# A change to a kernel

A Trainium2 kernel in Tile for eight cores. Each change is traced through the code before it is run; then its result is given, and at the end why.

## The inputs

From the reference program:

~~~python
kernel_name = 'mk_macaron_d1_jaxref_r8_359144'
~~~

The reference program's inputs, by name, type and shape, before any split over the cores:

~~~text
L0_attn_x: bfloat16 [2, 1024, 128]
L0_attn_Wq: bfloat16 [16, 128, 64]
L0_attn_Wk: bfloat16 [16, 128, 64]
L0_attn_Wv: bfloat16 [16, 128, 64]
L0_attn_Wo: bfloat16 [1024, 128]
L0_attn_gamma: bfloat16 [128]
L0_attn_beta: bfloat16 [128]
L0_ffn_shared_w1: bfloat16 [512, 128]
L0_ffn_shared_b1: bfloat16 [512]
L0_ffn_shared_w2: bfloat16 [128, 512]
L0_ffn_shared_b2: bfloat16 [128]
L0_ffn_router_w: bfloat16 [8, 128]
L0_ffn_router_b: bfloat16 [8]
L0_ffn_spec_w1: bfloat16 [8, 512, 128]
L0_ffn_spec_b1: bfloat16 [8, 512]
L0_ffn_spec_w2: bfloat16 [8, 128, 512]
L0_ffn_spec_b2: bfloat16 [8, 128]
~~~

## The kernel

This version passes the check below.

~~~python
from contextlib import ExitStack
from concourse import mybir, bass
F32 = mybir.dt.float32
BF = mybir.dt.bfloat16
U32 = mybir.dt.uint32
AF = mybir.ActivationFunctionType
OP = mybir.AluOpType
ENG = mybir.EngineType
GROUPS = [list(range(8))]
ALL = ("core_a", "core_b", "hbm")
def input_shard_spec():
    return {
        "L0_attn_x": (None, ALL, None),
        "L0_attn_Wq": (ALL, None, None),
        "L0_attn_Wk": (ALL, None, None),
        "L0_attn_Wv": (ALL, None, None),
        "L0_attn_Wo": (ALL, None),
    }
def kernel(tc, ins, outs):
    nc = tc.nc
    PS = bass.MemoryType.PSUM
    with (
        tc.tile_pool(name="const", bufs=1) as cp,
        tc.tile_pool(name="hbuf", bufs=7) as hp,
        tc.tile_pool(name="pbuf", bufs=4) as pp,
        tc.tile_pool(name="ps", bufs=2, space=PS) as ps_s,
        tc.tile_pool(name="pw", bufs=2, space=PS) as ps_w,
        tc.tile_pool(name="po", bufs=2, space=PS) as ps_o,
        tc.manual_schedule(engines={ENG.PE, ENG.Activation, ENG.DVE, ENG.Pool, ENG.SP}),
    ):
        Kernel(nc, tc, ins, outs, cp, hp, pp, ps_s, ps_w, ps_o).run()
class Kernel:
    def __init__(self, nc, tc, ins, outs, cp, hp, pp, ps_s, ps_w, ps_o):
        self.nc, self.tc, self.ins, self.out = nc, tc, ins, outs[0]
        self.cp, self.hp, self.pp, self.ps_s, self.ps_w, self.ps_o = cp, hp, pp, ps_s, ps_w, ps_o
        self.uid = 0
    def T(self, shape, dt, name):
        self.uid += 1
        return self.cp.tile(shape, dt, name=f"{name}_{self.uid}")
    def loads(self):
        nc, ins, T = self.nc, self.ins, self.T
        self.x0 = T([128, 2, 128], BF, "x0")
        nc.sync.dma_start(out=self.x0[:], in_=ins["L0_attn_x"].rearrange("b p d -> p b d"))
        w1_s, w2_s = ins["L0_ffn_shared_w1"], ins["L0_ffn_shared_w2"]
        w1_e, w2_e = ins["L0_ffn_spec_w1"], ins["L0_ffn_spec_w2"]
        self.w1raw, self.w2 = [None] * 9, [None] * 9
        def tr1(lo, hi):
            t = T([128, (hi - lo) * 512], BF, "w1T")
            src = w1_s[:, :] if lo == 0 else w1_e[lo - 1 : hi - 1].rearrange("e f d -> (e f) d")
            nc.sync.dma_start_transpose(out=t[:], in_=src)
            for e in range(lo, hi):
                self.w1raw[e] = t[:, (e - lo) * 512 : (e - lo + 1) * 512]
        def tr2(lo, hi):
            t = T([128, 4, (hi - lo) * 128], BF, "w2T")
            src = w2_s[:, :] if lo == 0 else w2_e[lo - 1 : hi - 1].rearrange("e d f -> (e d) f")
            nc.sync.dma_start_transpose(out=t[:], in_=src)
            for e in range(lo, hi):
                self.w2[e] = t[:, :, (e - lo) * 128 : (e - lo + 1) * 128]
        self.w1p = T([128, 9, 512], BF, "w1p")
        self.rw = T([8, 128], BF, "rw")
        self.rb = T([8, 1], BF, "rb")
        self.zero = T([128, 512], BF, "zero")
        nc.vector.memset(self.zero[:], 0.0)
        self.b2 = T([128, 128], BF, "b2")
        nc.vector.memset(self.b2[:], 0.0)
        nc.scalar.dma_start(out=self.rw[:], in_=ins["L0_ffn_router_w"][:, :])
        nc.scalar.dma_start(out=self.rb[:], in_=ins["L0_ffn_router_b"].rearrange("(e o) -> e o", o=1))
        for lo in (1, 3, 5, 7):
            tr1(lo, lo + 2)
        tr2(1, 5)
        tr1(0, 1)
        tr2(5, 9)
        tr2(0, 1)
        self.wq, self.wk, self.wv = (T([128, 2, 64], BF, n) for n in ("wq", "wk", "wv"))
        self.wo = T([128, 128], BF, "wo")
        nc.sync.dma_start(out=self.wq[:], in_=ins["L0_attn_Wq"].rearrange("h d e -> d h e"))
        nc.sync.dma_start(out=self.wk[:], in_=ins["L0_attn_Wk"].rearrange("h d e -> d h e"))
        nc.sync.dma_start(out=self.wv[:], in_=ins["L0_attn_Wv"].rearrange("h d e -> d h e"))
        nc.sync.dma_start(out=self.wo[:], in_=ins["L0_attn_Wo"][:, :])
        self.gam, self.bet = T([128, 128], BF, "gam"), T([128, 128], BF, "bet")
        nc.sync.dma_start(out=self.gam[:], in_=ins["L0_attn_gamma"].rearrange("(o d) -> o d", o=1).to_broadcast([128, 128]))
        nc.sync.dma_start(out=self.bet[:], in_=ins["L0_attn_beta"].rearrange("(o d) -> o d", o=1).to_broadcast([128, 128]))
    def consts(self):
        nc, ins, T = self.nc, self.ins, self.T
        self.ident = T([128, 128], BF, "ident")
        nc.vector.memset(self.ident[:], 0.0)
        self.amat = T([128, 128], BF, "amat")
        nc.vector.memset(self.amat[:], 0.0)
        self.mhalf = T([128, 2], F32, "mhalf")
        nc.vector.memset(self.mhalf[:], -0.5)
        self.vaug = [T([128, 8, 2, 65], BF, f"vaug{b}") for b in range(2)]
        self.xnb = [T([128, 128], BF, f"xnb{b}") for b in range(2)]
        self.combp = [T([128, 128], BF, f"combp{b}") for b in range(2)]
        for b in range(2):
            nc.vector.memset(self.xnb[b][:, 127:128], 1.0)
            nc.vector.memset(self.combp[b][:], 0.0)
            nc.vector.memset(self.combp[b][:, 8:9], 1.0)
        i = self.ident[:]
        a = self.amat[:]
        nc.gpsimd.affine_select(out=a, in_=a, pattern=[[0, 128]], compare_op=OP.not_equal, fill=-1.0, base=-127, channel_multiplier=1)
        nc.gpsimd.affine_select(out=a, in_=a, pattern=[[-1, 128]], compare_op=OP.not_equal, fill=1.0, base=0, channel_multiplier=1)
        nc.gpsimd.affine_select(out=i, in_=i, pattern=[[-1, 128]], compare_op=OP.not_equal, fill=1.0, base=0, channel_multiplier=1)
        nc.gpsimd.dma_start(out=self.w1p[127:128, 0, :], in_=ins["L0_ffn_shared_b1"].rearrange("(o f) -> o f", o=1))
        nc.gpsimd.dma_start(out=self.w1p[127:128, 1:9, :], in_=ins["L0_ffn_spec_b1"].rearrange("(o e) f -> o e f", o=1))
        self.iota8 = T([128, 2, 2, 8], F32, "iota8")
        nc.gpsimd.iota(self.iota8[:], pattern=[[0, 4], [1, 8]], base=0, channel_multiplier=0, allow_small_or_imprecise_dtypes=True)
        for b in range(2):
            nc.vector.memset(self.vaug[b][:, :, :, 64:65], 1.0)
        warm = T([128, 1], F32, "warm")
        nc.scalar.activation(warm[:], self.mhalf[:, 0:1], AF.Gelu_apprx_tanh)
    def router(self):
        nc, ins, T = self.nc, self.ins, self.T
        rwf, r127 = T([8, 128], F32, "rwf"), T([8, 1], F32, "r127")
        nc.gpsimd.tensor_copy(r127[:], self.rw[:, 127:128])
        nc.gpsimd.tensor_scalar(rwf[:], self.rw[:], r127[:], None, op0=OP.subtract)
        nc.gpsimd.tensor_copy(rwf[:, 127:128], self.rb[:])
        rhl = T([8, 2, 128], BF, "rhl")
        nc.gpsimd.tensor_copy(rhl[:, 0, :], rwf[:])
        nc.gpsimd.tensor_tensor(rhl[:, 1, :], rwf[:], rhl[:, 0, :], op=OP.subtract)
        nc.gpsimd.dma_start(out=self.b2[0:8, :], in_=ins["L0_ffn_spec_b2"][:, :])
        nc.gpsimd.dma_start(out=self.b2[8:9, :], in_=ins["L0_ffn_shared_b2"].rearrange("(o d) -> o d", o=1))
        self.rhl = rhl
    def router_T(self):
        nc, T, rhl = self.nc, self.T, self.rhl
        prt = self.ps_w.tile([128, 2, 8], BF, name="prt", tag="w")
        for k in range(2):
            nc.tensor.transpose(prt[:, k, :], rhl[:, k, :], self.ident[0:8, 0:8])
        self.rT = T([128, 2, 8], BF, "rT")
        nc.vector.tensor_copy(self.rT[:], prt[:])
    def rstd(self, srcs, eps):
        nc, T = self.nc, self.T
        n = len(srcs)
        mv = T([128, n, 2], F32, "mv")
        for i, s in enumerate(srcs):
            st = T([128, 6], F32, "st")
            nc.vector.bn_stats(st[:], s)
            nc.vector.bn_aggr(mv[:, i, :], st[:])
        rs = T([128, n], F32, "rs")
        ve = T([128, n], F32, "ve")
        nc.vector.tensor_scalar_add(ve[:], mv[:, :, 1], eps)
        nc.gpsimd.tensor_tensor(rs[:], ve[:], self.mhalf[:, 0:n], op=OP.pow)
        return [(mv[:, i, 0:1], rs[:, i : i + 1]) for i in range(n)]
    def normal(self, out, src, m):
        self.nc.vector.tensor_scalar(out, src, m[0], m[1], op0=OP.subtract, op1=OP.mult)
    def transposed(self, src, out):
        pt = self.ps_w.tile([128, 128], BF, name="pt", tag="w")
        self.nc.tensor.transpose(pt[:], src, self.ident[:])
        self.nc.vector.tensor_copy(out, pt[:])
    def logits(self, xnT, n):
        nc, T = self.nc, self.T
        pl = self.ps_w.tile([128, n, 8], F32, name="pl", tag="w")
        m8, ix = T([128, n, 8], F32, "m8"), T([128, n, 8], U32, "ix")
        for i in range(n):
            for k in range(2):
                nc.tensor.matmul(pl[:, i, :], lhsT=xnT[i][:], rhs=self.rT[:, k, :], start=(k == 0), stop=(k == 1))
        lg = T([128, n, 8], F32, "lg")
        nc.vector.tensor_copy(lg[:], pl[:])
        for i in range(n):
            nc.vector.max(m8[:, i, :], lg[:, i, :])
            nc.vector.max_index(ix[:, i, :], m8[:, i, :], lg[:, i, :])
        ixf, df = T([128, n, 2], F32, "ixf"), T([128, n], F32, "df")
        nc.vector.tensor_tensor(df[:], m8[:, :, 0], m8[:, :, 1], op=OP.subtract)
        nc.vector.tensor_copy(ixf[:], ix[:, :, 0:2])
        eq = T([128, n, 2, 8], F32, "eq")
        wide = ixf[:].rearrange("p n (k o) -> p n k o", o=1).to_broadcast([128, n, 2, 8])
        nc.vector.tensor_tensor(eq[:], self.iota8[:, 0:n], wide, op=OP.is_equal)
        return df, eq
    def gate_weights(self, df, eq, n, halves, by_exp):
        nc, T = self.nc, self.T
        th, gw = T([128, n], F32, "th"), T([128, n, 2], F32, "gw")
        if by_exp:
            e1 = T([128, n], F32, "e1")
            nc.scalar.activation(th[:], df[:], AF.Exp, scale=-1.0)
            nc.vector.tensor_scalar(e1[:], th[:], 2.0, 2.0, op0=OP.mult, op1=OP.add)
            nc.vector.reciprocal(gw[:, :, 0], e1[:])
            nc.vector.tensor_tensor(gw[:, :, 1], gw[:, :, 0], th[:], op=OP.mult)
        else:
            nc.scalar.activation(th[:], df[:], AF.Tanh, scale=0.5)
            nc.vector.tensor_scalar(gw[:, :, 0], th[:], 0.25, 0.25, op0=OP.mult, op1=OP.add)
            nc.vector.tensor_scalar(gw[:, :, 1], th[:], -0.25, 0.25, op0=OP.mult, op1=OP.add)
        comb = T([128, n, 8], F32, "comb")
        cTs = {}
        wide = gw[:].rearrange("p n (k o) -> p n k o", o=1).to_broadcast([128, n, 2, 8])
        nc.vector.tensor_tensor(eq[:], eq[:], wide, op=OP.mult)
        nc.vector.tensor_tensor(comb[:], eq[:, :, 0, :], eq[:, :, 1, :], op=OP.add)
        for i, b in enumerate(halves):
            nc.gpsimd.tensor_copy(self.combp[b][:, 0:8], comb[:, i, :])
        return {b: comb[:, i, :] for i, b in enumerate(halves)}
    def gate_transposes(self, halves):
        nc = self.nc
        out = {}
        for b in halves:
            cT = self.T([128, 128], BF, "cT")
            self.transposed(self.combp[b][:], cT[:])
            out[b] = cT
        return out
    def warm(self, n):
        if n:
            pz = self.ps_s.tile([128, 512], F32, name="pz", tag="s")
            for _ in range(n):
                self.nc.tensor.matmul(pz[:], lhsT=self.zero[:, 0:128], rhs=self.zero[:], start=True, stop=True)
    def prep(self, e, on_act, tag="w"):
        nc = self.nc
        pw = (self.ps_w if tag == "w" else self.ps_o).tile([128, 512], F32, name="pw", tag=tag)
        nc.tensor.matmul(pw[:], lhsT=self.amat[:], rhs=self.w1raw[e], start=True, stop=True)
        if on_act:
            nc.scalar.copy(self.w1p[0:127, e, :], pw[0:127, :])
        else:
            nc.vector.tensor_copy(self.w1p[0:127, e, :], pw[0:127, :])
    def up(self, es, xnT, n):
        ph = self.ps_s.tile([128, 4 * len(es), n], F32, name="ph", tag="s")
        for k, e in enumerate(es):
            for c in range(4):
                self.nc.tensor.matmul(ph[:, 4 * k + c, :], lhsT=self.w1p[:, e, c * 128 : (c + 1) * 128], rhs=xnT, start=True, stop=True)
        return ph
    def gelu(self, ph, es, n):
        hb = self.hp.tile([128, 4 * len(es), n], BF, name="hb", tag="h")
        self.nc.scalar.activation(hb[:], ph[:], AF.Gelu_apprx_tanh)
        return hb
    def down(self, hb, es, b, cT):
        nc = self.nc
        py = self.ps_o.tile([128, len(es), 128], F32, name="py", tag="o")
        for k, e in enumerate(es):
            for c in range(4):
                nc.tensor.matmul(py[:, k, :], lhsT=hb[:, 4 * k + c, :], rhs=self.w2[e][:, c, :], start=(c == 0), stop=(c == 3 and e > 0))
            if e == 0:
                nc.tensor.matmul(py[:, k, :], lhsT=cT[b][:], rhs=self.b2[:], start=False, stop=True)
        return py
    def add_up(self, py, es, b, comb, src, acc, last):
        for k, e in enumerate(es):
            base = src if e == 1 else acc
            scale = 0.5 if e == 0 else comb[b][:, e - 1 : e]
            self.nc.vector.scalar_tensor_tensor(last if e == 0 else acc, py[:, k, :], scale, base, op0=OP.mult, op1=OP.add)
    def ffn1(self, open_collective):
        T, es = self.T, self.EXPERTS
        src = {b: self.x0[:, b, :] for b in range(2)}
        xnT = [T([128, 128], BF, "xnT1") for _ in range(2)]
        up = lambda b, k: self.up(es[k], xnT[b][:], 128)
        self.warm(8)
        ms = [self.rstd([src[b]], 1e-5)[0] for b in range(2)]
        self.router()
        h, ph = {}, {}
        self.normal(self.xnb[0][:, 0:127], src[0][:, 0:127], ms[0])
        self.transposed(self.xnb[0][:], xnT[0][:])
        self.prep(1, True)
        self.normal(self.xnb[1][:, 0:127], src[1][:, 0:127], ms[1])
        self.prep(2, False, "o")
        self.transposed(self.xnb[1][:], xnT[1][:])
        self.prep(3, True, "o")
        self.prep(4, False)
        ph[0] = up(0, 0)
        h[0, 0] = self.gelu(ph[0], es[0], 128)
        self.prep(5, False, "o")
        ph[1] = up(0, 1)
        h[0, 1] = self.gelu(ph[1], es[1], 128)
        self.prep(6, False)
        self.router_T()
        self.prep(7, True, "o")
        self.prep(8, False, "o")
        de = self.logits(xnT, 2)
        ph[2] = up(0, 2)
        h[0, 2] = self.gelu(ph[2], es[2], 128)
        comb = self.gate_weights(*de, 2, [0, 1], False)
        self.nc.gpsimd.tensor_scalar(self.b2[0:8, :], self.b2[0:8, :], 2.0, None, op0=OP.mult)
        self.cc = open_collective()
        ph[3] = up(0, 3)
        h[0, 3] = self.gelu(ph[3], es[3], 128)
        acc = T([128, 2, 128], F32, "x1")
        self.x1 = {b: acc[:, b, :] for b in range(2)}
        cT, py = {}, {}
        def mm(b, k):
            py[b, k] = self.down(h[b, k], es[k], b, cT)
        def add(b, k):
            self.add_up(py[b, k], es[k], b, comb, src[b], self.x1[b], self.x1[b])
        def up1(b, k):
            h[b, k] = self.gelu(up(b, k), es[k], 128)
        mm(0, 0)
        add(0, 0)
        mm(0, 1)
        add(0, 1)
        self.prep(0, True)
        self.warm(1)
        cT.update(self.gate_transposes([0, 1]))
        up1(0, 4)
        up1(1, 0)
        mm(0, 2)
        add(0, 2)
        up1(1, 1)
        mm(0, 3)
        add(0, 3)
        mm(0, 4)
        add(0, 4)
        up1(1, 2)
        m = self.rstd([self.x1[0]], 1e-5)[0]
        mm(1, 0)
        self.fold_T()
        self.ln2(0, m)
        up1(1, 3)
        mm(1, 1)
        self.ln2_send(0)
        add(1, 0)
        self.fold()
        add(1, 1)
        up1(1, 4)
        self.load_table(AF.Exp)
        for k in (2, 3, 4):
            mm(1, k)
            add(1, k)
        self.warm(2)
    def load_table(self, func):
        self.nc.scalar.activation(self.T([128, 1], F32, "tab")[:], self.mhalf[:, 0:1], func)
    def fold_T(self):
        nc = self.nc
        self.wqT, self.wkT = self.T([128, 2, 128], BF, "wqT"), self.T([128, 128], BF, "wkT")
        nc.gpsimd.memset(self.wqT[:], 0.0)
        pt = self.ps_w.tile([128, 128], BF, name="pt", tag="w")
        nc.tensor.transpose(pt[:], self.wq[:].rearrange("p h e -> p (h e)"), self.ident[:])
        for h in range(2):
            hs = slice(h * 64, (h + 1) * 64)
            nc.vector.tensor_copy(self.wqT[hs, h, :], pt[hs, :])
        self.transposed(self.wk[:].rearrange("p h e -> p (h e)"), self.wkT[:])
    def fold(self):
        nc = self.nc
        pm = self.ps_w.tile([128, 2, 128], F32, name="pm", tag="w")
        for h in range(2):
            nc.tensor.matmul(pm[:, h, :], lhsT=self.wqT[:, h, :], rhs=self.wkT[:], start=True, stop=True)
        self.wm = self.T([128, 2, 128], BF, "wm")
        nc.vector.tensor_copy(self.wm[:], pm[:])
    def ln2(self, b, m):
        self.xn2[b] = self.T([128, 128], BF, "xn2")
        self.normal(self.xn2[b][:], self.x1[b], m)
    def ln2_send(self, b):
        s = self.T([128, 128], BF, "xsend")
        self.transposed(self.xn2[b][:], s[:])
        n = self.cc.remote_dma_broadcast_einops(self.xa[b][:], s[:], remote_sem=self.cc.sems[b], repeat="R p f -> S p R f")
        self.cc.wait_inc(self.cc.sems[b], n, acquire=[self.xa[b][:]])
    def qkv(self, b, half, what, on_act=False):
        nc = self.nc
        xT = self.xa[b][:].rearrange("p r t -> p (r t)")
        sl = slice(half * 512, (half + 1) * 512)
        copy = nc.scalar.copy if on_act else nc.vector.tensor_copy
        if what != "v":
            pq = self.ps_w.tile([128, 4, 128], F32, name="pq", tag="w")
            nc.tensor.matmul(pq[:], lhsT=self.wm[:, what, :], rhs=xT[:, sl], start=True, stop=True)
            copy(self.qm[b][:, half * 4 : half * 4 + 4, what, :], pq[:])
        else:
            pv = self.ps_w.tile([128, 4, 128], F32, name="pv", tag="w")
            for i in range(4):
                t0 = half * 4 + i
                nc.tensor.matmul(pv[:, i, :], lhsT=xT[:, t0 * 128 : (t0 + 1) * 128], rhs=self.wv[:].rearrange("p h e -> p (h e)"), start=True, stop=True)
            copy(self.vaug[b][:, half * 4 : half * 4 + 4, :, 0:64], pv[:].rearrange("p i (h e) -> p i h e", h=2))
    def scores(self, b, u):
        j, t0, t1 = u
        nc = self.nc
        s = self.ps_s.tile([128, 4, 256], F32, name="s", tag="s")
        for i in range(t0, t1):
            nc.tensor.matmul(s[:, i - t0, :], lhsT=self.xa[b][:, i, :], rhs=self.qm[b][:, j].rearrange("p h s -> p (h s)"), start=True, stop=True)
        return s
    def probs(self, u, s):
        j, t0, t1 = u
        nc, n = self.nc, t1 - t0
        p = self.pp.tile([128, n, 2, 128], BF, name="p", tag="P")
        nc.scalar.activation(p[:].rearrange("p n h s -> p n (h s)"), s[:, 0:n, :], AF.Exp, scale=0.125)
        if t1 == j + 1:
            d = p[:, n - 1]
            nc.gpsimd.affine_select(out=d, in_=d, pattern=[[0, 2], [1, 128]], compare_op=OP.is_ge, fill=0.0, base=0, channel_multiplier=-1)
        return p
    def av(self, b, u, p):
        j, t0, t1 = u
        nc = self.nc
        if j % 2 == 0 and t0 == 0:
            self.o = self.ps_o.tile([128, 2, 2, 65], F32, name="o", tag="o")
        for i in range(t0, t1):
            for h in range(2):
                nc.tensor.matmul(self.o[:, j % 2, h, :], lhsT=p[:, i - t0, h, :], rhs=self.vaug[b][:, i, h, :], start=(j % 2 == 0 and h == 0 and i == 0), stop=(j % 2 == 1 and h == 1 and i == j))
    def norm(self, b, m):
        nc, o = self.nc, self.o
        rz = self.T([128, 2, 2], F32, "rz")
        nc.vector.reciprocal(rz[:], o[:, :, :, 64])
        ob = self.T([128, 2, 2, 64], BF, "ob")
        nc.vector.tensor_tensor(ob[:], o[:, :, :, 0:64], rz[:].rearrange("p a (h o) -> p a h o", o=1).to_broadcast([128, 2, 2, 64]), op=OP.mult)
        return ob
    def turn(self, ob):
        nc = self.nc
        pt = self.ps_w.tile([128, 2, 128], BF, name="pto", tag="w")
        for k in range(2):
            nc.tensor.transpose(pt[:, k, :], ob[:, k].rearrange("p h e -> p (h e)"), self.ident[:])
        oT = self.T([128, 2, 128], BF, "oT")
        nc.vector.tensor_copy(oT[:], pt[:])
        return oT
    def project(self, b, m, oT):
        nc = self.nc
        py = self.ps_w.tile([128, 2, 128], F32, name="pyo", tag="w")
        for k in range(2):
            nc.tensor.matmul(py[:, k, :], lhsT=oT[:, k, :], rhs=self.wo[:], start=True, stop=True)
        nc.vector.tensor_copy(self.ysend[b][:, 2 * m : 2 * m + 2, :], py[:])
    def send_y(self, b):
        n = self.cc.remote_dma_broadcast_einops(self.yr[b][:], self.ysend[b][:], remote_sem=self.cc.sems[2 + b], rearrange="R P S F -> S P R F")
        self.cc.wait_inc(self.cc.sems[2 + b], n, acquire=[self.yr[b][:]])
    def attention(self, order, fillers):
        units = []
        for b, j in order:
            units += [(b, (j, 0, j + 1))] if j < 4 else [(b, (j, 0, 4)), (b, (j, 4, j + 1))]
        n = len(units)
        S = {0: self.scores(*units[0])}
        P = {}
        later = []
        for i in range(n + 2):
            if i < n:
                P[i] = self.probs(units[i][1], S[i])
            if i + 1 < n:
                S[i + 1] = self.scores(*units[i + 1])
            for due in [x for x in later if x[0] <= i]:
                due[1]()
                later.remove(due)
            for f in fillers.get(i, []):
                f()
            if i >= 2:
                b, u = units[i - 2]
                self.av(b, u, P[i - 2])
                if u[0] % 2 == 1 and u[2] == u[0] + 1:
                    self.after_pair(b, u[0] // 2, i, later)
        return [f for _, f in later]
    def after_pair(self, b, m, i, later):
        ob = self.norm(b, m)
        cell = {}
        def one():
            cell["oT"] = self.turn(ob)
        def two():
            self.project(b, m, cell["oT"])
        later += [(i + 2, one), (i + 3, two)]
    def ysum(self, b):
        nc = self.nc
        py = self.ps_w.tile([128, 128], F32, name="pys", tag="w")
        for r in range(8):
            nc.tensor.matmul(py[:], lhsT=self.ident[:], rhs=self.yr[b][:, r, :], start=(r == 0), stop=(r == 7))
        y = self.T([128, 128], F32, "y")
        nc.vector.tensor_tensor(y[:], py[:], self.xn2[b][:], op=OP.add)
        return y
    def ln3(self, b, y):
        nc, T = self.nc, self.T
        (m,) = self.rstd([y[:]], 1e-3)
        yn = T([128, 128], F32, "yn")
        nc.vector.scalar_tensor_tensor(yn[:], y[:], m[0], self.gam[:], op0=OP.subtract, op1=OP.mult)
        self.x2[b] = T([128, 128], F32, "x2")
        nc.vector.scalar_tensor_tensor(self.x2[b][:], yn[:], m[1], self.x1b[b][:], op0=OP.mult, op1=OP.add)
    def ln4(self, b):
        (m,) = self.rstd([self.x2[b][:]], 1e-5)
        self.normal(self.xnb[b][:, 0:127], self.x2[b][:, 0:127], m)
    def ln4_T(self, b):
        self.xnT2[b] = self.T([128, 128], BF, "xnT2")
        self.transposed(self.xnb[b][:], self.xnT2[b][:])
    def finish(self, b, osend):
        nc = self.nc
        n = self.cc.remote_dma_broadcast_einops(self.orec[b][:], osend[:], remote_sem=self.cc.sems[4 + b], repeat="R p f -> S p R f")
        self.cc.wait_inc(self.cc.sems[4 + b], n, acquire=[self.orec[b][:]])
        nc.sync.dma_start(out=self.out[b].rearrange("(r p) d -> p r d", p=128), in_=self.orec[b][:])
    def ffn2(self, b, ph, pieces):
        T, es = self.T, self.EXPERTS
        acc, osend = T([128, 128], F32, "x3"), T([128, 128], BF, "osend")
        de = self.logits([self.xnT2[b]], 1)
        hb, cT = {}, {}
        for k in range(5):
            hb[k] = self.gelu(ph[k], es[k], 128)
            if k == 0:
                comb = self.gate_weights(*de, 1, [b], False)
            if k + 2 < 5:
                ph[k + 2] = self.up(es[k + 2], self.xnT2[b][:], 128)
            if k == 2:
                cT = self.gate_transposes([b])
            py = self.down(hb[k], es[k], b, cT)
            for f in pieces.get(k, []):
                f()
            self.add_up(py, es[k], b, comb, self.x2[b][:], acc[:], osend[:])
        return osend
    EXPERTS = ([1, 2], [3, 4], [5, 6], [7, 8], [0])
    def run(self):
        T, tc = self.T, self.tc
        two = lambda shape, dt, name: [T(shape, dt, name + str(b)) for b in range(2)]
        self.xn2, self.x1b, self.x2, self.xnT2, self.x3 = ({} for _ in range(5))
        self.xa, self.yr, self.orec, self.ysend = (two([128, 8, 128], BF, n) for n in ("xa", "yr", "orec", "ysend"))
        self.qm = two([128, 8, 2, 128], BF, "qm")
        self.loads()
        self.consts()
        shared = [t[:] for t in self.xa + self.yr + self.orec]
        with ExitStack() as stack:
            self.ffn1(lambda: stack.enter_context(tc.collective(replica_groups=GROUPS, shared_outs=shared, sems=6)))
            m1 = self.rstd([self.x1[1]], 1e-5)[0]
            for w, act in ((0, True), (1, True), ("v", False)):
                self.qkv(0, 0, w, act)
            Q = lambda b, half, w: (lambda: self.qkv(b, half, w))
            st = {}
            def l2():
                self.ln2(1, m1)
                self.ln2_send(1)
                for b in range(2):
                    self.x1b[b] = T([128, 128], F32, "x1b")
                    self.nc.gpsimd.tensor_tensor(self.x1b[b][:], self.x1[b], self.bet[:], op=OP.add)
            up = lambda b, k: self.up(self.EXPERTS[k], self.xnT2[b][:], 128)
            rest = self.attention(
                [(0, j) for j in range(8)] + [(1, j) for j in (2, 3, 4, 5, 6, 7, 0, 1)],
                {
                    0: [Q(0, 1, 0)],
                    1: [Q(0, 1, 1), l2],
                    2: [Q(0, 1, "v")],
                    6: [Q(1, 0, 0)],
                    7: [Q(1, 0, 1)],
                    8: [Q(1, 0, "v")],
                    10: [Q(1, 1, 0)],
                    11: [Q(1, 1, 1)],
                    14: [Q(1, 1, "v")],
                    16: [lambda: self.send_y(0)],
                    19: [lambda: st.update(y=self.ysum(0)), lambda: self.ln3(0, st["y"])],
                    20: [lambda: self.ln4(0)],
                    22: [lambda: self.ln4_T(0)],
                },
            )
            self.load_table(AF.Gelu_apprx_tanh)
            ph = {0: up(0, 0)}
            rest[0]()
            ph[1] = up(0, 1)
            for f in rest[1:]:
                f()
            self.send_y(1)
            osend = self.ffn2(0, ph, {4: [lambda: st.update(y=self.ysum(1))]})
            self.finish(0, osend)
            self.warm(6)
            self.ln3(1, st["y"])
            self.ln4(1)
            self.ln4_T(1)
            osend = self.ffn2(1, {0: up(1, 0), 1: up(1, 1)}, {})
            self.finish(1, osend)
~~~

## The check

Each version is built for the chip and then run in the instruction-level simulator with its race detector on. The run must end, and the outputs must be finite and agree with the reference within bounds. A version can fail by a data race, a semaphore race, a deadlock, NaN or inf, wrong values, a read of memory that it has not written, or a refusal by the build. The simulator fills memory that was never written with NaN and refuses most reads of bytes that still belong to an earlier tile. Tile gives a tile its slot at its first write; tiles of one tag take their slots in the order in which the code first writes them, while other ready work may be reordered; a deadlock over slots is found when the kernel is built. The race detector takes semaphore waits and drains, with what follows from them, as order. Queue order serves between TensorE's matmuls and transposes, except in the row-tile case below; on another engine it does not order a compute instruction's write after an earlier compute instruction's read, whatever the distance. It also counts as data races, when nothing orders them, two engines on one PSUM bank and 32-partition quadrant, reads included; two matmuls from different row tiles of one tiling mode into one bank and quadrant; and two Pool instructions in which different Q7 cores both read or both write the same 16 partitions, the cores being counted from each operand's start partition. A wait on an engine's compute instruction covers its earlier compute instructions. Most reads of SBUF or PSUM bytes last written under another tensor's name are refused, padding included.

## Change 1, to the kernel above

~~~diff
--- before.py
+++ after.py
@@ -375,10 +375,10 @@
                 nc.tensor.matmul(self.o[:, j % 2, h, :], lhsT=p[:, i - t0, h, :], rhs=self.vaug[b][:, i, h, :], start=(j % 2 == 0 and h == 0 and i == 0), stop=(j % 2 == 1 and h == 1 and i == j))
     def norm(self, b, m):
         nc, o = self.nc, self.o
-        rz = self.T([128, 2, 2], F32, "rz")
-        nc.vector.reciprocal(rz[:], o[:, :, :, 64])
+        rz = self.rz[:, b, m]
+        nc.vector.reciprocal(rz, o[:, :, :, 64])
         ob = self.T([128, 2, 2, 64], BF, "ob")
-        nc.vector.tensor_tensor(ob[:], o[:, :, :, 0:64], rz[:].rearrange("p a (h o) -> p a h o", o=1).to_broadcast([128, 2, 2, 64]), op=OP.mult)
+        nc.vector.tensor_tensor(ob[:], o[:, :, :, 0:64], rz.rearrange("p a (h o) -> p a h o", o=1).to_broadcast([128, 2, 2, 64]), op=OP.mult)
         return ob
     def turn(self, ob):
         nc = self.nc
@@ -450,14 +450,71 @@
     def ln4_T(self, b):
         self.xnT2[b] = self.T([128, 128], BF, "xnT2")
         self.transposed(self.xnb[b][:], self.xnT2[b][:])
-    def finish(self, b, osend):
-        nc = self.nc
+    def in_range(self):
+        nc, T = self.nc, self.T
+        rz = self.rz[:].rearrange("p b m a h -> p (b m a h)")
+        c, e = T([128, 32], F32, "c"), T([128, 32], F32, "e")
+        nc.vector.tensor_scalar(c[:], rz, 1e-20, 1e20, op0=OP.max, op1=OP.min)
+        nc.vector.tensor_tensor(e[:], c[:], rz, op=OP.is_equal)
+        nc.vector.tensor_reduce(self.osend[0][:, 128:129], e[:], axis=mybir.AxisListType.X, op=OP.min)
+    def all_in_range(self):
+        nc, T = self.nc, self.T
+        f = T([128, 1], BF, "f")
+        nc.vector.tensor_reduce(f[:], self.orec[0][:, :, 128], axis=mybir.AxisListType.X, op=OP.min)
+        pf = self.ps_w.tile([1, 1], F32, name="pf", tag="w")
+        nc.tensor.matmul(pf[:], lhsT=f[:], rhs=self.combp[0][:, 8:9], start=True, stop=True)
+        cnt = T([1, 1], mybir.dt.int32, "cnt")
+        nc.vector.tensor_copy(cnt[:], pf[:])
+        return cnt
+    def guarded_attention(self, b, amask):
+        nc, T = self.nc, self.T
+        for j in range(8):
+            if j % 2 == 0:
+                self.o = self.ps_o.tile([128, 2, 2, 65], F32, name="o", tag="o")
+            for h in range(2):
+                s = self.ps_s.tile([128, 8, 128], F32, name="s", tag="s")
+                for i in range(0, j + 1, 4):
+                    k = min(i + 4, j + 1)
+                    nc.tensor.matmul(s[:, i:k, :], lhsT=self.qm[b][:, j, h, :], rhs=self.xa[b][:, i:k, :], start=True, stop=True)
+                nc.vector.tensor_tensor(s[:, j, :], s[:, j, :], amask[:], op=OP.add)
+                m = self.hp.tile([128, 2], F32, name="m", tag="m")
+                nc.vector.tensor_reduce(m[:, 0:1], s[:, 0 : j + 1, :], axis=mybir.AxisListType.XY, op=OP.max)
+                nc.vector.tensor_scalar(m[:, 1:2], m[:, 0:1], -0.125, None, op0=OP.mult)
+                p = self.pp.tile([128, 8, 128], BF, name="pg", tag="P")
+                nc.scalar.activation(p[:, 0 : j + 1, :], s[:, 0 : j + 1, :], AF.Exp, scale=0.125, bias=m[:, 1:2])
+                pt = self.ps_w.tile([128, 8, 128], BF, name="ptg", tag="w")
+                for i in range(j + 1):
+                    nc.tensor.transpose(pt[:, i, :], p[:, i, :], self.ident[:])
+                pT = self.pp.tile([128, 8, 128], BF, name="pTg", tag="P")
+                nc.vector.tensor_copy(pT[:, 0 : j + 1, :], pt[:, 0 : j + 1, :])
+                for i in range(j + 1):
+                    nc.tensor.matmul(self.o[:, j % 2, h, :], lhsT=pT[:, i, :], rhs=self.vaug[b][:, i, h, :], start=(j % 2 == 0 and h == 0 and i == 0), stop=(j % 2 == 1 and h == 1 and i == j))
+            if j % 2 == 1:
+                self.project(b, j // 2, self.turn(self.norm(b, j // 2)))
+    def again(self, shared):
+        nc, tc = self.nc, self.tc
+        amask = self.T([128, 128], F32, "amask")
+        nc.gpsimd.memset(amask[:], 0.0)
+        nc.gpsimd.affine_select(out=amask[:], in_=amask[:], pattern=[[-1, 128]], compare_op=OP.is_ge, fill=-3e38, base=0, channel_multiplier=1)
+        for b in range(2):
+            self.guarded_attention(b, amask)
+        with tc.collective(replica_groups=GROUPS, shared_outs=shared, sems=6) as self.cc:
+            for b in range(2):
+                self.send_y(b)
+            for b in range(2):
+                self.ln3(b, self.ysum(b))
+                self.ln4(b)
+                self.ln4_T(b)
+                self.ffn2(b, {k: self.up(self.EXPERTS[k], self.xnT2[b][:], 128) for k in range(2)}, {})
+                self.finish(b)
+    def finish(self, b):
+        nc, osend = self.nc, self.osend[b]
         n = self.cc.remote_dma_broadcast_einops(self.orec[b][:], osend[:], remote_sem=self.cc.sems[4 + b], repeat="R p f -> S p R f")
         self.cc.wait_inc(self.cc.sems[4 + b], n, acquire=[self.orec[b][:]])
-        nc.sync.dma_start(out=self.out[b].rearrange("(r p) d -> p r d", p=128), in_=self.orec[b][:])
+        nc.sync.dma_start(out=self.out[b].rearrange("(r p) d -> p r d", p=128), in_=self.orec[b][:, :, 0:128])
     def ffn2(self, b, ph, pieces):
         T, es = self.T, self.EXPERTS
-        acc, osend = T([128, 128], F32, "x3"), T([128, 128], BF, "osend")
+        acc, osend = T([128, 128], F32, "x3"), self.osend[b]
         de = self.logits([self.xnT2[b]], 1)
         hb, cT = {}, {}
         for k in range(5):
@@ -471,15 +528,17 @@
             py = self.down(hb[k], es[k], b, cT)
             for f in pieces.get(k, []):
                 f()
-            self.add_up(py, es[k], b, comb, self.x2[b][:], acc[:], osend[:])
-        return osend
+            self.add_up(py, es[k], b, comb, self.x2[b][:], acc[:], osend[:, 0:128])
     EXPERTS = ([1, 2], [3, 4], [5, 6], [7, 8], [0])
     def run(self):
         T, tc = self.T, self.tc
         two = lambda shape, dt, name: [T(shape, dt, name + str(b)) for b in range(2)]
         self.xn2, self.x1b, self.x2, self.xnT2, self.x3 = ({} for _ in range(5))
         self.xa, self.yr, self.orec, self.ysend = (two([128, 8, 128], BF, n) for n in ("xa", "yr", "orec", "ysend"))
+        self.orec[0] = T([128, 8, 130], BF, "orec0")
         self.qm = two([128, 8, 2, 128], BF, "qm")
+        self.rz = T([128, 2, 4, 2, 2], F32, "rz")
+        self.osend = [T([128, 130], BF, "osend0"), T([128, 128], BF, "osend1")]
         self.loads()
         self.consts()
         shared = [t[:] for t in self.xa + self.yr + self.orec]
@@ -522,11 +581,14 @@
             for f in rest[1:]:
                 f()
             self.send_y(1)
-            osend = self.ffn2(0, ph, {4: [lambda: st.update(y=self.ysum(1))]})
-            self.finish(0, osend)
+            self.ffn2(0, ph, {2: [self.in_range], 4: [lambda: st.update(y=self.ysum(1))]})
+            self.finish(0)
             self.warm(6)
             self.ln3(1, st["y"])
             self.ln4(1)
             self.ln4_T(1)
-            osend = self.ffn2(1, {0: up(1, 0), 1: up(1, 1)}, {})
-            self.finish(1, osend)
+            self.ffn2(1, {0: up(1, 0), 1: up(1, 1)}, {3: [lambda: st.update(n=self.all_in_range())]})
+            self.finish(1)
+        n = self.nc.values_load(st["n"][0:1, 0:1], min_val=0, max_val=128)
+        with tc.If(n < 128):
+            self.again(shared)
~~~

### Trace

1. Hunks in order.
- `norm`: the private `rz` tile becomes `self.rz[:, b, m]`, a [128,2,2] slice of one const tile.
- New `in_range`: const tiles `c`, `e`; writes `self.osend[0][:, 128:129]`.
- New `all_in_range`: reads `orec[0][:, :, 128]`; tag "w" PSUM tile `pf`; const tiles `f`, `cnt`.
- New `guarded_attention` and `again`: tags "o", "s", "w", "P", a new tag "m" in `hp`, and a second collective with 6 semaphores.
- `finish`: sends `self.osend[b][:]`; the output DMA reads columns 0:128.
- `ffn2`: `add_up` now writes `osend[:, 0:128]`.
- `run`: `orec[0]` is [128,8,130], `osend` is [128,130] and [128,128], `rz` is [128,2,4,2,2], and calls, `values_load` and `tc.If` are added at the end.

2. Is every `rz` slice written before `in_range` reads all 32 columns? `after_pair` calls `norm(b, m)` at once. Order (0,0..7) gives m=0..3 for b=0. Order (1: 2..7,0,1) gives m=1,2,3,0 for b=1. That is 8 slices of 4, so 32 columns. `in_range` is traced from `ffn2(0, ...)`, after `attention` returns. It and the reciprocals are on DVE with tracked dependencies. All 32 are written under the name `rz`.

3. Does the flag have the right value? `c` clamps `rz` to 1e-20..1e20, and `e` is 1.0 where equal. A causal softmax sum over ordinary scores keeps its reciprocal inside these limits, so min gives 1.0, exact in bf16. The output is a bf16 reduction with `op=OP.min`, which accumulates nothing, so no sum loses precision. Whether the builder objects to the dtype is not printed.

4. Count in `all_in_range`: `orec[0][:, :, 128]` is [128,8], reduced over the free axis to [128,1]. The matmul has K=128 and M=1 against `combp[0][:, 8:9]`. That column is set by `nc.vector.memset(self.combp[b][:, 8:9], 1.0)`, and later copies write only `0:8`. The result is 128.0, converted to int32 128. `n < 128` is then false, and the main result stands. The matmul writes one partition of `pf`, and the copy reads that partition only.

5. Could this read wait for ever? It is traced at k=3 of `ffn2(1)`, after `finish(0)` has traced the send and `wait_inc(..., acquire=[self.orec[b][:]])`. Every core sends output 0 without needing flag 1, so the wait has a producer on each core. No cycle appears.

6. Space: PSUM "s" is [128,8,128] fp32 = 4096 B, as before with `[128,4,256]`, giving 2 slots × 2 banks. "ptg" is 8×128×2 = 2048 B, one bank. "P" tiles are 2048 B as before. Two "w" and two "o" banks make 8 in all. SBUF growth is small. The unused first `orec0` from `two(...)` is never written; `self.orec[0]` is replaced before `shared` is built.

7. Operands in the guarded branch: each `s[:, i:k, :]` matmul covers at most 4×128 = 512 fp32, one bank, since i is 0 or 4. `tensor_tensor(s, s, amask)` has one PSUM input. Pool touches only tiles in SBUF. The probabilities and bias are in SBUF. For j=0 a single block is made, for j=3 four, for j=7 eight; the reads are `0 : j + 1` and match the writes. `is_ge` with pattern -1 and multiplier 1 keeps key ≤ query. These are legal, and the branch should not run.

8. Now the send buffer. Who writes `osend[0]`, 130 columns wide? `add_up` with `osend[:, 0:128]` writes columns 0 to 127 when e == 0. `in_range` writes `self.osend[0][:, 128:129]`, column 128 alone. Does any line write column 129? `consts` memsets `ident`, `amat`, `mhalf`, `xnb`, `combp` and `vaug`; `loads` memsets `zero` and `b2`. `run` only calls `T([128, 130], BF, "osend0")`. No line writes column 129.

9. Does something read column 129? `finish(0)` calls `remote_dma_broadcast_einops(self.orec[b][:], osend[:], ...)` with the full slice. Per partition it reads 260 bytes, of which bytes 258 and 259 were never written. It copies them into `orec[0][:, r, 129]` on all eight cores. The shapes [128,8,130] and [128,130] agree, so the call has no mismatch to stop it earlier.

10. Does narrowing elsewhere close that? The output DMA reads `[:, :, 0:128]` and the flag reads column 128, so column 129 never reaches the output or a calculation. That keeps the numbers clean but does not remove the read by the send itself. The bytes hold the fill NaN, or belong to an earlier tile if the slot was reused; the const pool uses distinct names, so the former is likelier. The check names a read of unwritten memory as a failure, padding included for stale names.

11. `osend[1]` is [128,128], fully written by `osend[:, 0:128]`, and `orec[1]` stays [128,8,128]. The fault is confined to `finish(0)`, on every core and every schedule.

12. The tail: `values_load(st["n"][0:1, 0:1], ...)` reads the int32 `cnt`, written by `tensor_copy(cnt[:], pf[:])`. How the builder treats a collective inside `tc.If` under the manual schedule is not visible, so nothing rests on it.

13. Weighing: the flag, count, branch and PSUM sizes hold. The certain item is the unwritten column 129 of `osend0`, read by the first output send before the flag can be evaluated. The forecast is a refusal or NaN report at that DMA, classed as a read of never-written memory. The remaining doubt is whether a plain copy of unused padding is flagged.

Verdict before the run: it reads memory that it has not written, or goes out of bounds (chance of passing: 27 in 100).

### Result

The version read memory that it had not written, or went out of bounds.

~~~text
concourse.bass_interp.WorkerFailure: Worker process crashed during simulation: 1 (exit code 1), 2 (exit code 1), 3 (exit code 1), 5 (exit code 1)
Worker 1 raised RuntimeError: Attempt to read data for sbuf tensor osend0_13_126 (id: 17) accessed memory that's partially uninitialized
(The other workers' errors are in this exception's `raised`, and on stderr.)
~~~

## Trying a fix

Steps 8 and 9 found this fault: `osend0_13_126` is the [128, 130] tile whose column 129 no line writes, and `finish(0)` sends it whole. The repair must write that column; one memset keeps the 130-column send and the flag in column 128.

~~~diff
--- before.py
+++ after.py
@@ -540,4 +540,5 @@
         self.rz = T([128, 2, 4, 2, 2], F32, "rz")
         self.osend = [T([128, 130], BF, "osend0"), T([128, 128], BF, "osend1")]
+        self.nc.vector.memset(self.osend[0][:, 129:130], 0.0)
         self.loads()
         self.consts()
~~~

Columns 0:128 come from `add_up`, 128 from `in_range` and 129 from the memset, so the send reads only written bytes and nothing overwrites the padding. The memset adds one early Vector write and no space. The first fault may have hidden one in the later flag path: the count of 128, `values_load` or the untaken `tc.If`. The build already accepted that path, so passing is likely. Chance of passing: 80 in 100.

The patched version passed the check.

The run confirms that writing column 129 ends the refusal, and that the send and flag path pass in the simulator; it was not run on a chip. The patch cures the fault and gives up nothing of the change. "The repair must write that column" is too strong: by the code, the send and its destination could both stop before column 129, as `osend[:, 0:129]` and `orec[0][:, :, 0:129]` (not run).

## Why change 1 failed

The deciding rule is the check's own: most reads of memory that the version has not written fail, this send's among them, whether or not the value is used later. Before the change the send tile had 128 columns and `add_up` wrote all of them, so sending it whole was safe.

By the code, a chip would only carry two stray bytes per partition from each sender into the padding of `orec[0]`, and nothing consumes them. Only the checker objects (not run on a chip).

The trace in hindsight. Steps 8 and 9 decided it, and they hold.

The result settles step 13's doubt: an unused padding column is flagged. Steps 3 and 12 left builder behaviour open; the failing version reached the simulation with those lines in it, and the patched version keeps them and passes, so the build accepts them.

To carry over. When a send tile is widened to carry an extra value and then sent whole, check that the column ranges of its writers together cover every column sent, padding included, or send only the columns that are written. A sum of their widths is not enough, since overlapping ranges can hide a gap.
